# A change to a kernel

A Trainium2 kernel in raw Bass. Each change is traced through the code before it is run; then its result is given, and at the end why.

## The inputs

From the reference program:

~~~python
kernel_name = 'mk_recurrent_d2_jaxref_r8_e2d2df'
~~~

The reference program's inputs, by name, type and shape:

~~~text
L0_attn_x: float32 [2, 2048, 128]
L0_attn_Wq: float32 [128, 128]
L0_attn_bq: float32 [128]
L0_attn_Wk: float32 [128, 128]
L0_attn_bk: float32 [128]
L0_attn_Wv: float32 [128, 128]
L0_attn_bv: float32 [128]
L0_attn_Wo: float32 [128, 128]
L0_attn_bo: float32 [128]
L0_attn_rw: float32 [16, 8, 64]
L0_ffn_Wg: float32 [128, 8]
L0_ffn_W1: float32 [8, 128, 256]
L0_ffn_b1: float32 [8, 256]
L0_ffn_W2: float32 [8, 256, 128]
L0_ffn_b2: float32 [8, 128]
L1_attn_rope_cos: float32 [508, 4]
L1_attn_rope_sin: float32 [508, 4]
L1_attn_wq: float32 [128, 128]
L1_attn_wk: float32 [128, 128]
L1_attn_wv: float32 [128, 128]
L1_attn_wo: float32 [128, 128]
L1_attn_q_norm_w: float32 [8]
L1_attn_k_norm_w: float32 [8]
L1_ffn_Wg: float32 [128, 8]
L1_ffn_bg: float32 [8]
L1_ffn_W1: float32 [8, 128, 512]
L1_ffn_W2: float32 [8, 512, 128]
~~~

## The kernel

This version passes the check below. Parts that the changes do not touch are left out, as marked.

~~~python
from contextlib import ExitStack
import concourse.bass as bass
from concourse import mybir
F32 = mybir.dt.float32
BF16 = mybir.dt.bfloat16
ALU = mybir.AluOpType
ACT = mybir.ActivationFunctionType
X_AXIS = mybir.AxisListType.X
P = 128
BATCH, SEQ, D = 2, 2048, 128
TOK = BATCH * SEQ
TILES = TOK // P
CHUNK = 512
CHUNKS = TOK // CHUNK
TPC = CHUNK // P
HEADS = 16
DK = D // HEADS
PAIRS = HEADS // 2
# ... lines 19 to 22 left out
PARTS = 3
# ... lines 24 to 33 left out
HEAD_ROWS = 64
SHIFT = 32
# ... lines 36 to 38 left out
def bc(ap, shape):
    return ap.to_broadcast(shape)
def stage_semaphores(k, ctx, stage, again=False):
    nc, taken = k.nc, []
    if not again:
        return lambda name: k.whole.enter_context(nc.semaphore(stage + name))
    def clear(failed, *_):
        if failed:
            return
        with nc.Block() as block:
            @block.gpsimd
            def _(pool):
                for semaphore in taken:
                    pool.sem_clear(semaphore)
    def sem(name):
        taken.append(ctx.enter_context(nc.semaphore(stage + name)))
        return taken[-1]
    ctx.push(clear)
    return sem
def constants(k, pool):
    cleared = k.cleared
    for ap, value in k.clear:
        pool.memset(ap, value).then_inc(k.rw_cleared, 1)
    pool.memset(k.ident[:, :], 0.0).then_inc(cleared, 1)
    pool.memset(k.identb[:, :], 0.0).then_inc(cleared, 1)
    pool.memset(k.ones[:, :], 1.0)
    pool.memset(k.before[:, :], 1.0).then_inc(cleared, 1)
# ... lines 66 to 75 stand in the diff
    for m in (k.ident, k.identb):
# ... lines 77 to 88 stand in the diff
    pool.wait_ge(cleared, n + 2)
    for e in range(EXPERTS):
        pool.memset(k.weight_rank[:, e:e + 1], float(EXPERTS - e))
    k.identities_cleared = n + 2
def normalise(k, tag, Wg, wait_gate, rows=None, load=None, x_dram=None):
    nc = k.nc
    x, xnT, bank = k.x, k.xnT, k.bank
    with ExitStack() as ctx:
        sem = stage_semaphores(k, ctx, f"{tag}_")
        xc = ctx.enter_context(nc.sbuf_tensor(f"{tag}_centred", [P, TILES, D], F32))
        sq = rows if rows is not None else ctx.enter_context(nc.sbuf_tensor(f"{tag}_squares", [P, TILES, D], F32))
        st = ctx.enter_context(nc.sbuf_tensor(f"{tag}_stats", [P, 5, TILES], F32))
        total, mean, var, root, rstd = (st[:, i, :] for i in range(5))
        summed, centred, squared, varred, rooted, scaled, normed, turned, evacuated = (
            sem(n) for n in ("summed", "centred", "squared", "varred", "rooted", "scaled", "normed",
                             "turned", "evacuated"))
        block = ctx.enter_context(nc.Block())
# ... lines 106 to 109 left out
            def _(sp):
                if x_dram is not None:
                    k.load_gate(sp)
                    x_tiles = x_dram.rearrange("b (t p) d -> p (b t) d", p=P)
                    for g in range(GROUPS):
                        sp.dma_start(x[:, tiles(g), :], x_tiles[:, tiles(g), :]).then_inc(k.x_in[g], 16)
                load(sp)
        @block.vector
        def _(dve):
            def centre(g):
                if x_dram is not None:
                    dve.wait_ge(k.x_in[g], 16)
                nc.vector.tensor_reduce(total[:, tiles(g)], x[:, tiles(g), :], X_AXIS, ALU.add).then_inc(summed, 1)
                dve.wait_ge(summed, 2 * g + 1)
                nc.vector.tensor_scalar(mean[:, tiles(g)], total[:, tiles(g)], 1.0 / D, None, ALU.mult).then_inc(summed, 1)
                dve.wait_ge(summed, 2 * g + 2)
                nc.vector.tensor_tensor(xc[:, tiles(g), :], x[:, tiles(g), :],
                                        bc(mean[:, tiles(g)].unsqueeze(2), [P, GT, D]), ALU.subtract).then_inc(centred, 1)
            def variance(g):
                dve.wait_ge(squared, g + 1)
                nc.vector.tensor_reduce(total[:, tiles(g)], sq[:, tiles(g), :], X_AXIS, ALU.add).then_inc(varred, 1)
                dve.wait_ge(varred, 2 * g + 1)
                nc.vector.tensor_scalar(var[:, tiles(g)], total[:, tiles(g)], 1.0 / D, LN_EPS, ALU.mult, ALU.add).then_inc(varred, 1)
                dve.wait_ge(rooted, g + 1)
                nc.vector.reciprocal(rstd[:, tiles(g)], root[:, tiles(g)]).then_inc(scaled, 1)
# ... lines 135 to 140 left out
        def _(pool):
            if x_dram is not None:
                constants(k, pool)
            for g in range(GROUPS):
                pool.wait_ge(scaled, g + 1)
                nc.gpsimd.tensor_tensor(sq[:, tiles(g), :], xc[:, tiles(g), :],
                                        bc(rstd[:, tiles(g)].unsqueeze(2), [P, GT, D]), ALU.mult).then_inc(normed, 1)
        @block.scalar
        def _(act):
            def square(g):
                act.wait_ge(centred, g + 1)
                nc.scalar.activation(sq[:, tiles(g), :], xc[:, tiles(g), :], ACT.Square).then_inc(squared, 1)
            def evacuate(g):
                for c in (2 * g, 2 * g + 1):
                    act.wait_ge(turned, c + 1)
                    nc.scalar.activation(xnT[:, c * CHUNK:(c + 1) * CHUNK], bank[:, 1 + c % 7, :], ACT.Copy).then_inc(evacuated, 1)
            square(0)
            for g in range(GROUPS):
                if g + 1 < GROUPS:
                    square(g + 1)
                act.wait_ge(varred, 2 * g + 2)
                nc.scalar.activation(root[:, tiles(g)], var[:, tiles(g)], ACT.Sqrt).then_inc(rooted, 1)
                if g:
                    evacuate(g - 1)
            evacuate(GROUPS - 1)
        @block.tensor
        def _(pe):
            if x_dram is not None:
                pe.wait_ge(k.cleared, k.identities_cleared)
            for g in range(GROUPS):
                pe.wait_ge(normed, g + 1)
                for c in (2 * g, 2 * g + 1):
                    if c >= 7:
                        pe.wait_ge(evacuated, c - 6)
                    for t in range(TPC):
                        mm = nc.tensor.transpose(bank[:, 1 + c % 7, t * P:(t + 1) * P], sq[:, c * TPC + t, :], k.ident[:, :])
                    mm.then_inc(turned, 1)
                if g == 0:
                    wait_gate(pe)
                for c in (2 * g, 2 * g + 1):
                    pe.wait_ge(evacuated, c + 1)
                    for t in range(c * TPC, (c + 1) * TPC):
                        nc.tensor.matmul(bank[:, LOGIT, t * EXPERTS:(t + 1) * EXPERTS], xnT[:, t * P:(t + 1) * P], Wg[:, :],
                                         start=True, stop=True)
def keys_and_routing(k, w, r0, rows, sorted_dram, qT, num_w, den_w, corrections):
    nc = k.nc
    xnT, bank = k.xnT, k.bank
    with ExitStack() as ctx:
        sem = stage_semaphores(k, ctx, "kr_", again=True)
        sb = lambda name, shape, dt=F32: ctx.enter_context(nc.sbuf_tensor(f"kr_{name}", shape, dt))
# ... lines 191 to 205 left out
        at = sb("at", [P, SLOT_TILES0])
# ... lines 207 to 209 left out
            sem(n) for n in ("cleared", "q_ready", "k_ready", "v_ready", "q_out", "k_out", "v_out", "feat_ready",
                             "feat_out", "kv_done", "kv_taken", "kvT_ready", "weights_out", "sums_ready", "sums_out",
                             "stepped", "exp_ready", "exped", "hot_ready", "counted", "slot_ready"))
        scattered = k.whole.enter_context(nc.semaphore("kr_scattered"))
        block = ctx.enter_context(nc.Block())
        COUNT_BANK, P_BANK, F_BANK, KV_BANK = 0, 1, 3, 7
        U = TILES // 2
# ... lines 217 to 220 left out
        def _(sp):
            k.load_late_weights(sp)
        @block.gpsimd
        def _(pool):
            pool.memset(v[:, :, :, 2 * DK + 1:32], 0.0).then_inc(cleared, 1)
            pool.memset(v[:, :, :, 2 * DK:2 * DK + 1], 1.0).then_inc(cleared, 1)
            pool.memset(eps[:, :], EPS).then_inc(cleared, 1)
            pool.memset(num_w[:, :, :, :], 0.0).then_inc(cleared, 1)
            pool.memset(den_w[:, :, :, :], 0.0).then_inc(cleared, 1)
            pool.wait_ge(k.zeros0_stored, 16 * ZERO_STORES)
            for i in range(2):
                pool.wait_ge(slot_ready, i + 1)
                for t in range(TILES):
                    pool.indirect_dma_start(sorted_dram, bass.IndirectOffsetOnAxis(ap=r0.slot[i][:, t:t + 1], axis=0),
                                            rows[:, t, :], None).then_inc(scattered, 16)
            pool.wait_ge(scattered, 16 * 2 * TILES)
        @block.tensor
        def _(pe):
# ... lines 239 to 290 left out
            for u in range(U):
                if u % 2 == 0 and u // 2 + 1 < CHUNKS:
                    project(u // 2 + 1)
                if u == 1:
                    pe.wait_ge(hot_ready, 1)
                    flat = mask[:, :, :].rearrange("p t e -> p (t e)")
# ... lines 297 to 339 left out
        def _(dve):
# ... lines 341 to 354 left out
            def weights(b):
                dve.wait_ge(kvT_ready, b + 1)
                turned = bank[:, COUNT_BANK, 2 * b * P:(2 * b + 2) * P].rearrange("p (j s e) -> p j s e", s=2, e=32)
# ... lines 358 to 360 left out
                for s in range(2):
                    cols = slice(2 * DK * s, 2 * DK * (s + 1))
# ... lines 363 to 472 left out
def sorted_pairs_of_experts(k, WB, r0, sorted_dram, made_dram):
    nc = k.nc
    bank = k.bank
    R = 3
    HB = HIDDEN0 // P
    FROM = (0, 4, 12, 24, 36, 48, 60, 68, SLOT_TILES0)
    NG = len(FROM) - 1
    NT = SLOT_TILES0 // TPC
    TR = 3
    with ExitStack() as ctx:
        sem = stage_semaphores(k, ctx, "ep_", again=True)
        sb = lambda name, shape, dt=F32: ctx.enter_context(nc.sbuf_tensor(f"ep_{name}", shape, dt))
# ... lines 485 to 491 left out
        block = ctx.enter_context(nc.Block())
        H_BANK, Y_BANK, T_BANK = 0, 3, 6
        dram_tiles = lambda d, g: d[FROM[g] * P:FROM[g + 1] * P, :].rearrange("(j p) d -> p j d", p=P)
        group = lambda g: slots[:, FROM[g]:FROM[g + 1], :]
        W2_AT, B1_AT, B2_AT = HIDDEN0, HIDDEN0 + HB * D, HIDDEN0 + HB * D + HB
        @block.sync
        def _(sp):
            for g in range(NG):
                sp.dma_start(group(g), dram_tiles(sorted_dram, g)).then_inc(x_in[g], 16)
            for g in range(NG):
                sp.wait_ge(y_out, FROM[g + 1])
                sp.dma_start(dram_tiles(made_dram, g), group(g)).then_inc(made_stored, 16)
            sp.wait_ge(made_stored, 16 * NG)
# ... lines 505 to 543 left out
        def _(dve):
            k.wait_late(dve)
            def fetch(j):
                at = dve.value_load(r0.weight_at[0:1, j:j + 1], min_val=0, max_val=(EXPERTS - 1) * STRIDE0)
                nc.vector.tensor_copy(wt[:, j % R, :], WB[:, bass.ds(at, STRIDE0)]).then_inc(w_ready, 1)
            for j in range(R - 1):
                fetch(j)
            for j in range(SLOT_TILES0):
                if j + R - 1 < SLOT_TILES0:
                    if j:
                        dve.wait_ge(y_out, j)
                    fetch(j + R - 1)
                dve.wait_ge(y_ready, j + 1)
                dve.wait_ge(x_turned, j // TPC + 1)
                nc.vector.tensor_tensor(slots[:, j, :], bank[:, Y_BANK + j % R, 0:D], wt[:, j % R, B2_AT:B2_AT + D], ALU.add).then_inc(y_out, 1)
        @block.scalar
        def _(act):
            def take(n):
                act.wait_ge(x_turned, n + 1)
                if n >= TR:
                    act.wait_ge(h_ready, (n - TR + 1) * TPC)
                nc.scalar.activation(slotsT[:, n % TR, :], bank[:, T_BANK + n % 2, :], ACT.Copy).then_inc(xT_out, 1)
            def relu(j):
                u = j % R
                act.wait_ge(h_ready, j + 1)
                if j >= R:
                    act.wait_ge(y_ready, j - R + 1)
                for i in range(HB):
                    nc.scalar.activation(hT[:, u, i * P:(i + 1) * P], bank[:, H_BANK + u, i * P:(i + 1) * P], ACT.Relu,
                                         bias=wt[:, u, B1_AT + i:B1_AT + i + 1]).then_inc(h_out, 1)
            take(0)
            take(1)
            relu(0)
            for j in range(SLOT_TILES0):
                if j % TPC == 1 and j // TPC + 2 < NT:
                    take(j // TPC + 2)
                if j + 1 < SLOT_TILES0:
                    relu(j + 1)
def queries_and_gate(k, w, r0, made_dram, qT, num_w, den_w, corrections, y):
    nc = k.nc
    bank = k.bank
    with ExitStack() as ctx:
        sem = stage_semaphores(k, ctx, "qg_", again=True)
        sb = lambda name, shape, dt=F32: ctx.enter_context(nc.sbuf_tensor(f"qg_{name}", shape, dt))
# ... lines 588 to 591 left out
        product = sb("product", [P, 2, CHUNK])
        gathered = [k.whole.enter_context(nc.semaphore(f"qg_gathered{n}")) for n in range(CHUNKS)]
        (feat_ready, feat_out, sums_ready, den_out, inverted, out_ready, s_ready, s_out, scaled, summed, gate_ready, gated, added) = (
            sem(n) for n in ("feat_ready", "feat_out", "sums_ready", "den_out", "inverted", "out_ready", "s_ready", "s_out",
                             "scaled", "summed", "gate_ready", "gated", "added"))
        block = ctx.enter_context(nc.Block())
        F_BANK, N_BANK, D_BANK, S_BANK = 0, 4, 6, 7
        @block.gpsimd
        def _(pool):
            for t in range(TILES):
                for i in range(2):
                    pool.indirect_dma_start(y[i][:, t, :], None, made_dram,
                                            bass.IndirectOffsetOnAxis(ap=r0.slot[i][:, t:t + 1], axis=0)).then_inc(gathered[t // TPC], 16)
        @block.tensor
        def _(pe):
# ... lines 607 to 615 left out
            def sums(n, s):
# ... lines 617 to 683 left out
        def _(dve):
# ... lines 685 to 705 left out
            def add(n):
                flat = lambda a: a[:, n * TPC:(n + 1) * TPC, :].rearrange("p t d -> p (t d)")
# ... lines 708 to 720 left out
PLACES = (((0, 0), (8, 0), (16, 1), (24, 1), (48, 0), (56, 2)),
          ((0, 0), (8, 1), (16, 0), (24, 1), (48, 2), (56, 0)))
LOADS = 2 * (len(PLACES[0]) + 1), 2 * len(PLACES[1])
SLOT_GROUPS = ((0, 13), (13, 26), (26, TILES), (TILES, SLOT_TILES))
def load_rows(k, eng, U, pair, i, done):
    to = (k.queries, k.keys)[i][pair % 2]
    b, p = divmod(pair, PAIRS)
    for h in range(2):
        of = slice(2 * DK * p + DK * h, 2 * DK * p + DK * (h + 1))
        for place, part in PLACES[i]:
            at = h * HEAD_ROWS + place
            eng.dma_start(to[at:at + DK, :], U[of, i, part, b * SEQ:(b + 1) * SEQ]).then_inc(done, 16)
        if i == 0:
            at = h * HEAD_ROWS + SHIFT
            eng.dma_start(to[at:at + PARTS, :], k.zeros[0:PARTS, :].bitcast(BF16)).then_inc(done, 16)
def route_and_operands(k, w, bg, rows, r, sorted_dram, slots_of, U, V):
    nc = k.nc
    bank, xnT = k.bank, k.xnT
    TG = 2
    COLS = TG * P
    NG = TOK // COLS
    GB = SEQ // COLS
    ROPED = TPC // TG
    R = 2
    QK = 2 * D
    with ExitStack() as ctx:
        sem = stage_semaphores(k, ctx, "ro_")
        sb = lambda name, shape, dt=F32: ctx.enter_context(nc.sbuf_tensor(f"ro_{name}", shape, dt))
# ... lines 749 to 756 left out
        at = sb("at", [P, SLOT_TILES])
# ... lines 758 to 775 left out
        block = ctx.enter_context(nc.Block())
        wide = [P, TILES, EXPERTS]
        NW = TILES * EXPERTS
        SUM_BANK, COUNT_BANK = 6, 7
# ... lines 780 to 785 left out
        turns = lambda g: g % GB >= GB - ROPED
        turned_until = lambda g: g // GB * ROPED + g % GB - (GB - ROPED) + 1
        @block.sync
        def _(sp):
            sp.wait_ge(scattered, 16 * TILES)
            for i, (a, b) in enumerate(SLOT_GROUPS):
                sp.dma_start(slots_of(a, b), sorted_dram[a * P:b * P, :].rearrange("(j p) d -> p j d", p=P)).then_inc(k.slots_in[i], 16)
        @block.gpsimd
        def _(pool):
            pool.wait_ge(k.zeros_stored, 16 * 8)
            pool.wait_ge(slot_ready, 1)
            for t in range(TILES):
                pool.indirect_dma_start(sorted_dram, bass.IndirectOffsetOnAxis(ap=r.slot[:, t:t + 1], axis=0),
                                        rows[:, t, :], None).then_inc(scattered, 16)
        @block.tensor
        def _(pe):
# ... lines 802 to 831 left out
            flat = hot[:, :, :].rearrange("p t e -> p (t e)")
# ... lines 833 to 883 left out
        def _(dve):
# ... lines 885 to 951 left out
            for i in range(2):
                for odd in range(2):
                    of = bc(norm[:, i * D + odd:i * D + DK:2].unsqueeze(1), [P, TPC, DK // 2])
# ... lines 955 to 1014 left out
def sorted_experts(k, tag, W1, W2, r, made_dram, slots_of, slotsT, U):
    nc = k.nc
    bank = k.bank
    HB = r.hidden // P
    R = 3
    with ExitStack() as ctx:
        sem = stage_semaphores(k, ctx, f"{tag}_")
        sb = lambda name, shape, dt=F32: ctx.enter_context(nc.sbuf_tensor(f"{tag}_{name}", shape, dt))
# ... lines 1023 to 1028 left out
        block = ctx.enter_context(nc.Block())
# ... lines 1030 to 1037 left out
        def _(sp):
            sp.wait_ge(rows_ready, 4)
            for pair in range(2):
                for i in range(2):
                    load_rows(k, sp, U, pair, i, (k.q_loaded, k.k_loaded)[i][pair])
            for a, b in SLOT_GROUPS:
                sp.wait_ge(y_out, b)
                sp.dma_start(made_dram[a * P:b * P, :].rearrange("(j p) d -> p j d", p=P), slots_of(a, b)).then_inc(k.made_stored, 16)
            sp.wait_ge(k.made_stored, 16 * len(SLOT_GROUPS))
# ... lines 1047 to 1088 left out
        def _(pool):
            for par in range(2):
                pool.memset(k.queries[par][:, :], 0.0).then_inc(rows_cleared, 1)
                pool.memset(k.keys[par][:, :], 0.0).then_inc(rows_cleared, 1)
                pool.memset(k.values[par][:, :, :, DK + 1:32], 0.0).then_inc(rows_cleared, 1)
                pool.memset(k.values[par][:, :, :, DK:DK + 1], 1.0).then_inc(rows_cleared, 1)
            pool.wait_ge(rows_cleared, 8)
            for par in range(2):
                pool.memset(k.keys[par][SHIFT:SHIFT + PARTS, :], 1.0).then_inc(rows_ready, 1)
                pool.memset(k.keys[par][HEAD_ROWS + SHIFT:HEAD_ROWS + SHIFT + PARTS, :], 1.0).then_inc(rows_ready, 1)
        @block.vector
        def _(dve):
            dve.wait_ge(k.experts_in, 32)
            for j in range(SLOT_TILES):
                u = j % R
                at = dve.value_load(r.weight_at[0:1, j:j + 1], min_val=0, max_val=(EXPERTS - 1) * r.hidden)
                if j >= R:
                    dve.wait_ge(y_ready, j - R + 1)
                nc.vector.tensor_copy(w1[:, u, :], W1[:, bass.ds(at, r.hidden)]).then_inc(w1_ready, 1)
                nc.vector.tensor_copy(w2[:, u, :], W2[:, bass.ds(at, HB * D)]).then_inc(w2_ready, 1)
        @block.scalar
        def _(act):
            def take(n):
# ... lines 1112 to 1114 left out
                cols = len(in_turn(n)) * P
                at = n % TR * CHUNK
                nc.scalar.activation(slotsT[:, at:at + cols], bank[:, T_BANK + n % T_BANKS, 0:cols], ACT.Copy).then_inc(xT_out, 1)
# ... lines 1118 to 1122 left out
            def keep(j):
                act.wait_ge(y_ready, j + 1)
                act.wait_ge(x_turned, j // TPC + 1)
                nc.scalar.activation(slot(j), bank[:, Y_BANK + j % R, 0:D], ACT.Copy).then_inc(y_out, 1)
            take(0)
            take(1)
            relu(0)
            for j in range(SLOT_TILES):
                if j % TPC == 1 and j // TPC + 2 < NT:
                    take(j // TPC + 2)
# ... lines 1133 to 1139 stand in the diff
    QC = SEQ // CHUNK
# ... lines 1141 to 1147 stand in the diff
    R = 3
    MR = 4 // WIDE
    S_BANK, M_BANK, O_BANK = 0, 3, 7
    PR = 16
# ... lines 1152 to 1159 stand in the diff
        sb = lambda name, shape, dt=F32: ctx.enter_context(nc.sbuf_tensor(f"at_{name}", shape, dt))
        queries, keys, values = k.queries, k.keys, k.values
        probs = k.shared[:, :].rearrange("p (n t) -> p n t", n=PR)
        tops = sb("tops", [P, 2, 2 * TPC, PER_TILE])
# ... lines 1164 to 1177 stand in the diff
        keys_of = lambda s: s // G * 2 + s % 2
        maximum_of = lambda a: (1 - head_of(a), a // (2 * QC), a // G * 2 % QC + a % 2)
        head_rows = lambda h: slice(h * HEAD_ROWS, (h + 1) * HEAD_ROWS)
        unit_bank = lambda u: M_BANK + u % MR * WIDE
# ... lines 1182 to 1201 stand in the diff
            def before_copy():
                pool.sem_inc(copy_allowed, 1)
            def load(pair):
                before_copy()
                for h in range(2):
                    at = pair * 2 * DK + h * DK
                    nc.gpsimd.tensor_copy(values[pair % 2][:, :, h, 0:DK], V[:, :, at:at + DK]).then_inc(v_loaded, 1)
            def parts(m):
                pool.wait_ge(neg_ready, m + 1)
                if m:
                    pool.wait_ge(shiftT_ready, m)
                of = lambda i: shift[:, :, :].rearrange("p t (h r) -> p h t r", h=2)[:, :, :, SHIFT + i]
# ... lines 1214 to 1216 left out
                nc.gpsimd.tensor_copy(of(0), src).then_inc(shift_step, 1)
                pool.wait_ge(shift_step, 4 * m + 1)
                nc.gpsimd.tensor_tensor(rest[0], src, of(0), ALU.subtract).then_inc(shift_step, 1)
                pool.wait_ge(shift_step, 4 * m + 2)
                before_copy()
                nc.gpsimd.tensor_copy(of(1), rest[0]).then_inc(shift_step, 1)
                pool.wait_ge(shift_step, 4 * m + 3)
                nc.gpsimd.tensor_tensor(rest[1], rest[0], of(1), ALU.subtract).then_inc(shift_step, 1)
# ... lines 1225 to 1238 stand in the diff
            for n in range(NCHUNKS):
# ... lines 1240 to 1247 stand in the diff
                    load(pair + 1)
                if pair >= NPAIRS - 2:
# ... lines 1250 to 1256 stand in the diff
            def free_bank(kind, n, s=0):
                turn = turn_of[kind, n, s]
                if turn >= R:
# ... lines 1260 to 1269 stand in the diff
                if a == 0 and c == 0:
                    for i, loaded in enumerate((q_loaded, k_loaded)):
                        pe.wait_ge(loaded[pair % 2], 16 * LOADS[i] * (pair // 2 + 1))
                u = m * UNITS + a // WIDE
                if a % WIDE == 0 and u >= MR:
                    pe.wait_ge(m_out, u - MR + 1)
                rows = head_rows(h)
                at = (c * TPC + qt) * P
                mm = nc.tensor.matmul(bank[:, unit_bank(u) + a % WIDE, :], queries[pair % 2][rows, at:at + P],
                                      keys[pair % 2][rows, kb * CHUNK:(kb + 1) * CHUNK], start=True, stop=True)
                if a % WIDE == WIDE - 1:
                    mm.then_inc(m_ready, 1)
            def shifts(m):
                pe.wait_ge(shift_ready, m + 1)
                free_bank("shifts", m)
                out = bank[:, bank_of("shifts", m), :].bitcast(BF16)
                for t in range(TPC):
                    mm = nc.tensor.transpose(out[:, t * P:(t + 1) * P], shift[:, t, :], k.identb[:, :])
                mm.then_inc(shiftT_ready, 1)
            def score(n, s):
                pair, c = divmod(n, QC)
                if s == 0:
                    pe.wait_ge(shift_in, 2 * (n + 1))
                free_bank("score", n, s)
                rows = head_rows(head_of(s))
                at = keys_of(s) * P
                nc.tensor.matmul(bank[:, bank_of("score", n, s), :], keys[pair % 2][rows, at:at + P],
                                 queries[pair % 2][rows, c * CHUNK:(c + 1) * CHUNK], start=True, stop=True).then_inc(s_ready, 1)
            def weigh(n, g, half):
                pair, c = divmod(n, QC)
                if g == 0 and half == 0:
                    if c == 0:
                        pe.wait_ge(v_loaded, 2 * (pair + 1))
                    if n:
                        pe.wait_ge(sums_out, n)
                pe.wait_ge(p_ready, n * S + G * g + 3 + half)
                kt = 2 * g + half
                for j in range(4):
                    q, h = divmod(j, 2)
                    s = G * g + 2 * h + half
                    mm = nc.tensor.matmul(bank[32 * j:32 * j + 32, O_BANK, 0:HALF], values[pair % 2][:, kt, h, :],
                                          probs[:, s % PR, q * HALF:(q + 1) * HALF], start=(kt == 0), stop=(kt == NK - 1),
# ... lines 1312 to 1325 stand in the diff
                maximum(1, a)
                if a == AHEAD // 2:
                    shifts(0)
                if a >= AHEAD - FIRST_SCORES:
                    score(0, a - (AHEAD - FIRST_SCORES))
            for n in range(NCHUNKS):
                last = n == NCHUNKS - 1
                ahead = (n + 1) * S + AHEAD
                for s in range(FIRST_SCORES, S if last else S + FIRST_SCORES):
                    score(n + s // S, s % S)
                    if ahead < NCHUNKS * S:
                        maximum(*divmod(ahead, S))
# ... lines 1338 to 1345 stand in the diff
                    if s % G == 3:
                        if g == 0:
                            weigh(n, g, 0)
# ... lines 1349 to 1355 stand in the diff
                act.wait_ge(shiftT_ready, m + 1)
                pair, c = divmod(m, QC)
                for h in range(2):
                    rows = slice(h * HEAD_ROWS + SHIFT, h * HEAD_ROWS + SHIFT + PARTS)
                    nc.scalar.activation(queries[pair % 2][rows, c * CHUNK:(c + 1) * CHUNK],
                                         bank[rows, bank_of("shifts", m), 0:HALF].bitcast(BF16), ACT.Copy).then_inc(shift_in, 1)
            def exponential(n, s):
                act.wait_ge(s_ready, n * S + s + 1)
                groups = n * (S // G) + s // G + 1 - PR // G
                if s % G == 0 and groups > 0:
                    act.wait_ge(p_used, groups)
                nc.scalar.activation(probs[:, s % PR, :], bank[:, bank_of("score", n, s), :], ACT.Exp).then_inc(p_ready, 1)
# ... lines 1368 to 1401 stand in the diff
                dve.wait_ge(m_out, (m + 1) * UNITS)
                nc.vector.tensor_reduce(neg[:, :], tops[:, m % 2], X_AXIS, ALU.max, negate=True).then_inc(neg_ready, 1)
            for m in range(NCHUNKS):
                for u in range(UNITS):
                    h, qt, kb = maximum_of(u * WIDE)
                    at = unit_bank(m * UNITS + u)
                    dve.wait_ge(m_ready, m * UNITS + u + 1)
                    nc.vector.tensor_reduce(tops[:, m % 2, h * TPC + qt, kb // WIDE:kb // WIDE + 1],
                                            bank[:, at:at + WIDE, :].rearrange("p b n -> p (b n)"), X_AXIS, ALU.max).then_inc(m_out, 1)
# ... lines 1411 to 1455 stand in the diff
                if n % 2 == 0:
                    act.wait_ge(r.gathered[n * TPC // GT], 16 * GT)
# ... lines 1458 to 1480 stand in the diff
            sp.wait_ge(k.stored, 16 * NG)
def build(nc, a, out):
    with ExitStack() as whole:
        def sb(ctx, name, shape, dt=F32):
            return ctx.enter_context(nc.sbuf_tensor(name, shape, dt))
        k, w = Core(), Core()
        k.nc = nc
        k.whole = whole
        k.bank = whole.enter_context(nc.psum_tensor("bank", [P, 8, CHUNK], F32))
        k.x = sb(whole, "x", [P, TILES, D])
        k.xnT = sb(whole, "xnT", [P, TOK])
# ... lines 1492 to 1498 stand in the diff
        w.woT = sb(whole, "woT", [P, D])
        w.norm_w = sb(whole, "norm_w", [P, 2, DK])
        w.cos = sb(whole, "cos", [P, TPC, DK // 2])
        w.sin = sb(whole, "sin", [P, TPC, DK // 2])
        w.Wg1 = sb(whole, "Wg1", [P, EXPERTS])
        w.bg1 = sb(whole, "bg1", [P, EXPERTS])
        early = whole.enter_context(nc.semaphore("early_weights_in"))
        late = whole.enter_context(nc.semaphore("late_weights_in"))
        g_rows = sb(whole, "g_rows", [P, TILES, D])
        k.before = sb(whole, "before", [P, P])
        k.zeros = sb(whole, "zeros", [P, SEQ // 2])
        k.number = sb(whole, "number", [P, SLOT_TILES0])
        k.tile_start = sb(whole, "tile_start", [P, TILES])
        k.zeros_ready = whole.enter_context(nc.semaphore("zeros_ready"))
        k.gate_in = whole.enter_context(nc.semaphore("block0_gate_in"))
        k.made_stored = whole.enter_context(nc.semaphore("made_stored"))
        k.stored = whole.enter_context(nc.semaphore("out_stored"))
        k.zeros_stored = whole.enter_context(nc.semaphore("zeros_stored"))
        sorted_dram = nc.dram_tensor("sorted_tokens", (SLOTS, D), F32).ap()
        made_dram = nc.dram_tensor("made_of_sorted", (SLOTS, D), F32).ap()
        k.zeros0_stored = whole.enter_context(nc.semaphore("zeros0_stored"))
# ... lines 1520 to 1522 left out
        r.gathered = [whole.enter_context(nc.semaphore(f"gathered{g}")) for g in range(GROUPS)]
        def gather(pool, t):
# ... lines 1525 to 1574 left out
        def load_weights(sp):
            sp.wait_ge(k.rw_cleared, len(k.clear))
            for to, of in early_loads:
                sp.dma_start(to, of).then_inc(early, 16)
# ... lines 1579 to 1585 left out
        def load_late_weights(sp):
            for to, of in late_loads:
                sp.dma_start(to, of).then_inc(late, 16)
# ... lines 1589 to 1593 left out
        k.cleared = whole.enter_context(nc.semaphore("constants_cleared"))
        k.rw_cleared = whole.enter_context(nc.semaphore("weights_cleared"))
        k.x_in = [whole.enter_context(nc.semaphore(f"x_in{g}")) for g in range(GROUPS)]
        normalise(k, "ln0", Wg0, lambda pe: pe.wait_ge(k.gate_in, 16), rows=g_rows, load=k.load_weights, x_dram=a["L0_attn_x"])
        keys_and_routing(k, w, r0, g_rows, sorted0_dram, qT, num_w, den_w, corrections)
        sorted_pairs_of_experts(k, WB, r0, sorted0_dram, made0_dram)
        queries_and_gate(k, w, r0, made0_dram, qT, num_w, den_w, corrections, [g_rows, y1])
# ... lines 1601 to 1604 left out
        k.experts_in = whole.enter_context(nc.semaphore("block1_experts_in"))
# ... lines 1606 to 1608 left out
        normalise(k, "ln1", w.Wg1, k.wait_late, rows=g_rows, load=load_experts)
        U = sb(whole, "operand_parts", [P, 2, PARTS, TOK], BF16)
        V = sb(whole, "attention_values", [P, SEQ // P, BATCH * D])
        more_slots = sb(whole, "more_slots", [P, SLOT_TILES - TILES, D])
        slots_of = lambda a, b: g_rows[:, a:b, :] if b <= TILES else more_slots[:, a - TILES:b - TILES, :]
        k.slots_in = [whole.enter_context(nc.semaphore(f"slots_in{i}")) for i in range(len(SLOT_GROUPS))]
        k.q_loaded, k.k_loaded = ([whole.enter_context(nc.semaphore(f"{n}_loaded{par}")) for par in range(2)] for n in ("q", "k"))
        route_and_operands(k, w, w.bg1, g_rows, r, sorted_dram, slots_of, U, V)
        k.queries = [sb(whole, f"queries{i}", [P, SEQ], BF16) for i in range(2)]
# ... lines 1618 to 1626 stand in the diff
    import concourse.bacc as _bacc
    from concourse import mybir as _mybir
    from concourse.bass_utils import run_bass_kernel_spmd as _run
    nc = _bacc.Bacc("TRN2", target_bir_lowering=False, num_devices=1)
    arrays, args = {}, {}
    for name, a in inputs.items():
# ... lines 1633 to 1635 left out
        elif name == "L0_ffn_b1":
# ... lines 1637 to 1639 left out
        args[name] = nc.dram_tensor(f"in_{name}_dram", a.shape, _mybir.dt.from_np(a.dtype), kind="ExternalInput").ap()
    out = nc.dram_tensor("out_dram", (BATCH, SEQ, D), F32, kind="ExternalOutput").ap()
    build(nc, args, out)
    r = _run(nc, [arrays], core_ids=[0])
    return r.results[0]["out_dram"]
~~~

## The check

Each version is built for the chip and then run in the instruction-level simulator with its race detector on. The run must end, and the outputs must be finite and agree with the reference within bounds. A version can fail by a data race, a semaphore race, a deadlock, NaN or inf, wrong values, a read of memory that it has not written, or a refusal by the build. The simulator fills memory that was never written with NaN and refuses most reads of bytes that still belong to an earlier tile.

## Change 1, to the kernel above

~~~diff
--- before.py
+++ after.py
@@ -66,10 +66,9 @@
     pool.memset(k.zeros[:, :], 0.0).then_inc(k.zeros_ready, 1)
     pool.iota(k.number[:, :], [[1, SLOT_TILES0]], base=0, channel_multiplier=0, allow_small_or_imprecise_dtypes=True)
     pool.iota(k.tile_start[:, :], [[P, TILES]], base=0, channel_multiplier=0, allow_small_or_imprecise_dtypes=True)
-    pool.memset(k.sum_columns[:, :], 0.0).then_inc(cleared, 1)
     pool.memset(k.pair_mask[:, :], 0.0).then_inc(cleared, 1)
     pool.memset(k.weight_rank[:, :], 0.0).then_inc(cleared, 1)
-    n = 6
+    n = 5
     pool.wait_ge(cleared, n)
     pool.affine_select(out=k.before[:, :], in_=k.before[:, :], compare_op=ALU.is_ge, fill=0.0, base=-1,
                        pattern=[[1, P]], channel_multiplier=-1)
@@ -77,12 +76,7 @@
         pool.affine_select(out=m[:, :], in_=m[:, :], compare_op=ALU.not_equal, fill=1.0, base=0,
                            pattern=[[-1, P]], channel_multiplier=1).then_inc(cleared, 1)
     n += 2
-    for group in range(4):
-        cols = k.sum_columns[:, 9 * group:9 * group + 9]
-        pool.affine_select(out=cols, in_=cols, compare_op=ALU.not_equal, fill=1.0, base=-32 * group,
-                           pattern=[[-1, 9]], channel_multiplier=1).then_inc(cleared, 1)
-        n += 1
-        pool.wait_ge(cleared, n)
+    pool.wait_ge(cleared, n)
     pool.memset(k.pair_mask[0:FEAT, 0:DK], 1.0).then_inc(cleared, 1)
     pool.wait_ge(cleared, n + 1)
     pool.memset(k.pair_mask[FEAT:P, DK:2 * DK], 1.0).then_inc(cleared, 1)
@@ -1133,7 +1127,20 @@
                 if j + 1 < SLOT_TILES:
                     relu(j + 1)
                 keep(j)
-def softmax_attention(k, U, V, attn, gather):
+def invert_sums(k, dve, pair):
+    dve.wait_ge(k.sums_in[pair % 2], 16 * 4 * (SEQ // CHUNK) * (pair // 2 + 1))
+    if pair >= 2:
+        dve.wait_ge(k.inv_stored[pair % 2], 16 * (pair // 2))
+    k.nc.vector.reciprocal(k.inverses[:, pair % 2, :], k.sums[:, pair % 2, :]).then_inc(k.inv_ready, 1)
+def store_inverses(k, sp, inverses_dram, pair):
+    sp.wait_ge(k.inv_ready, pair + 1)
+    sp.dma_start(inverses_dram[pair].rearrange("h (a i) -> (h a) i", i=32), k.inverses[:, pair % 2, :]).then_inc(k.inv_stored[pair % 2], 16)
+def load_inverses(k, sp, inverses_dram, scale_rows, pair):
+    b, p = divmod(pair, PAIRS)
+    for h in range(2):
+        to = 2 * DK * p + DK * h
+        sp.dma_start(scale_rows[to:to + DK, b * SEQ:(b + 1) * SEQ], inverses_dram[pair, h].partition_broadcast(DK)).then_inc(k.scales_in[b], 16)
+def softmax_attention(k, U, V, attnT, scale_rows, inverses_dram, gather):
     nc = k.nc
     bank = k.bank
     NK = SEQ // P
@@ -1141,7 +1148,7 @@
     NPAIRS = BATCH * PAIRS
     NCHUNKS = NPAIRS * QC
     S = 2 * NK
-    WIDE = 1
+    WIDE = 2
     PER_TILE = QC // WIDE
     UNITS = 2 * TPC * PER_TILE
     HALF = CHUNK // 2
@@ -1152,8 +1159,8 @@
     G = 4
     AHEAD = 16
     FIRST_SCORES = G
-    SUMS_AT, SHIFTS_AT, COPY_AT = 12, 28, 4
-    NSUMS = 2 * TPC * (DK + 1)
+    SHIFTS_AT, COPY_AT = 28, 4
+    SR = 2 * QC
     GATHERED = TILES // (2 * QC)
     with ExitStack() as ctx:
         sem = stage_semaphores(k, ctx, "at_")
@@ -1164,14 +1171,13 @@
         neg = sb("neg", [P, 2 * TPC])
         left = sb("left", [P, 2, 2 * TPC])
         shift = sb("shift", [P, TPC, P], BF16)
-        sumsT = sb("sumsT", [P, 2, HALF])
-        inv = sb("inv", [P, 2, QC * 2 * TPC])
-        sums_rows = sb("sums_rows", [P, 2, QC * NSUMS])
+        sumsT = sb("sumsT", [P, SR, HALF])
         (cleared, copy_allowed, v_loaded, m_ready, m_out, neg_ready, shift_step, shift_ready, shiftT_ready, shift_in, s_ready,
-         p_ready, p_used, sums_out, turned, sums_read, inv_ready, attn_out) = (
+         p_ready, p_used, sums_out) = (
             sem(n) for n in ("cleared", "copy_allowed", "v_loaded", "m_ready", "m_out", "neg_ready", "shift_step", "shift_ready",
-                             "shiftT_ready", "shift_in", "s_ready", "p_ready", "p_used", "sums_out", "turned", "sums_read", "inv_ready",
-                             "attn_out"))
+                             "shiftT_ready", "shift_in", "s_ready", "p_ready", "p_used", "sums_out"))
+        attn_in, sums_in, inv_ready = k.attn_in, k.sums_in, k.inv_ready
+        attn_until = lambda n: 16 * 4 * (n % (NCHUNKS // BATCH) // 2 + 1)
         q_loaded, k_loaded = k.q_loaded, k.k_loaded
         block = ctx.enter_context(nc.Block())
         head_of = lambda s: s // 2 % 2
@@ -1182,20 +1188,43 @@
         turns = [("shifts", 0, 0)]
         for n in range(NCHUNKS):
             for s in range(S):
-                if s == SUMS_AT and n:
-                    turns.append(("sums", n - 1, 0))
                 if s == SHIFTS_AT and n + 1 < NCHUNKS:
                     turns.append(("shifts", n + 1, 0))
                 turns.append(("score", n, s))
-        turns.append(("sums", NCHUNKS - 1, 0))
         turn_of = {of: i for i, of in enumerate(turns)}
         bank_of = lambda kind, n, s=0: S_BANK + turn_of[kind, n, s] % R
         @block.sync
         def _(sp):
-            for pair in range(2, NPAIRS):
-                sp.wait_ge(p_used, (pair - 1) * QC * S // G)
-                load_rows(k, sp, U, pair, 0, q_loaded[pair % 2])
-                load_rows(k, sp, U, pair, 1, k_loaded[pair % 2])
+            def place_sums(n):
+                pair, c = divmod(n, QC)
+                b, p = divmod(pair, PAIRS)
+                sp.wait_ge(sums_out, n + 1)
+                if pair >= 2 and c == 0:
+                    sp.wait_ge(inv_ready, pair - 1)
+                for j in range(4):
+                    q, h = divmod(j, 2)
+                    to = 2 * DK * p + DK * h
+                    at = b * SEQ + c * CHUNK + q * HALF
+                    sp.dma_start(attnT[to:to + DK, at:at + HALF], sumsT[32 * j:32 * j + DK, n % SR, :]).then_inc(attn_in[b][n % 2], 16)
+                    rows = h * HEAD_ROWS + (2 * c + q) * 8
+                    sp.dma_start(k.sums[rows:rows + 8, pair % 2, :],
+                                 sumsT[32 * j + DK:32 * j + DK + 1, n % SR, :].rearrange("o (a i) -> o a i", a=8)).then_inc(sums_in[pair % 2], 16)
+            for n in range(NCHUNKS):
+                pair, c = divmod(n, QC)
+                if c == 0 and 1 <= pair < NPAIRS - 1:
+                    sp.wait_ge(p_used, n * S // G)
+                    load_rows(k, sp, U, pair + 1, 0, q_loaded[(pair + 1) % 2])
+                    load_rows(k, sp, U, pair + 1, 1, k_loaded[(pair + 1) % 2])
+                place_sums(n)
+                if c == 2 and pair:
+                    store_inverses(k, sp, inverses_dram, pair - 1)
+                if n == (NPAIRS - 1) * QC:
+                    for par in range(2):
+                        sp.wait_ge(q_loaded[par], 16 * LOADS[0] * NPAIRS // 2)
+                        sp.wait_ge(k_loaded[par], 16 * LOADS[1] * NPAIRS // 2)
+                        sp.wait_ge(k.inv_stored[par], 16 * (NPAIRS // 2 - 1))
+                    for done in range(NPAIRS - 2):
+                        load_inverses(k, sp, inverses_dram, scale_rows, done)
         @block.gpsimd
         def _(pool):
             pool.memset(shift[:, :, :], 0.0).then_inc(cleared, 1)
@@ -1225,14 +1254,6 @@
                 pool.wait_ge(shift_step, 4 * m + 4)
                 before_copy()
                 nc.gpsimd.tensor_copy(of(2), rest[1]).then_inc(shift_ready, 1)
-            def normalise_sums(pair):
-                pool.wait_ge(sums_read, QC * (pair + 1))
-                pool.wait_ge(inv_ready, pair + 1)
-                of = sums_rows[:, pair % 2, :].rearrange("p (t h e) -> p t h e", h=2, e=DK + 1)
-                to = attn[:, :, pair * 2 * DK:(pair + 1) * 2 * DK]
-                nc.gpsimd.tensor_tensor(to.rearrange("p t (h e) -> p t h e", h=2), of[:, :, :, 0:DK],
-                                        bc(inv[:, pair % 2, :].rearrange("p (t h) -> p t h", h=2).unsqueeze(3), [P, NK, 2, DK]),
-                                        ALU.mult).then_inc(attn_out, 1)
             pool.wait_ge(cleared, 1)
             load(0)
             parts(0)
@@ -1240,8 +1261,6 @@
                 pair, c = divmod(n, QC)
                 if n + 1 < NCHUNKS:
                     parts(n + 1)
-                if c == 1 and pair:
-                    normalise_sums(pair - 1)
                 if c == 0 and pair + 1 < NPAIRS:
                     if pair:
                         pool.wait_ge(p_used, n * S // G)
@@ -1250,7 +1269,12 @@
                     first = (n - (NPAIRS - 2) * QC) * GATHERED
                     for t in range(first, first + GATHERED):
                         gather(pool, t)
-            normalise_sums(pair)
+            for par in range(2):
+                pool.wait_ge(attn_in[0][par], 16 * 4 * PAIRS * QC // 2)
+            pool.wait_ge(k.scales_in[0], 16 * 2 * PAIRS)
+            for c in range(QC):
+                of = slice(c * CHUNK, (c + 1) * CHUNK)
+                nc.gpsimd.tensor_tensor(attnT[:, of], attnT[:, of], scale_rows[:, of], ALU.mult).then_inc(k.attn_scaled, 1)
         @block.tensor
         def _(pe):
             pe.wait_ge(cleared, 1)
@@ -1260,10 +1284,8 @@
                     before, m, t = turns[turn - R]
                     if before == "score":
                         pe.wait_ge(p_ready, m * S + t + 1)
-                    elif before == "shifts":
+                    else:
                         pe.wait_ge(shift_in, 2 * (m + 1))
-                    else:
-                        pe.wait_ge(sums_read, m + 1)
             def maximum(m, a):
                 pair, c = divmod(m, QC)
                 h, qt, kb = maximum_of(a)
@@ -1312,14 +1334,6 @@
                                           tile_position=(0, 32 * j), skip_group_check=True)
                 if half == 1:
                     mm.then_inc(p_used, 1)
-            def transposed_sums(n):
-                pe.wait_ge(sums_out, n + 1)
-                free_bank("sums", n)
-                out = bank[:, bank_of("sums", n), 0:NSUMS].rearrange("p (q t e) -> p q t e", q=2, t=2)
-                for t in range(2):
-                    mm = nc.tensor.matmul(out[:, :, t, :], sumsT[:, n % 2, t * P:(t + 1) * P],
-                                          k.sum_columns[:, :].rearrange("p (q e) -> p q e", q=2), start=True, stop=True)
-                mm.then_inc(turned, 1)
             for a in range(S):
                 maximum(0, a)
             for a in range(AHEAD):
@@ -1338,8 +1352,6 @@
                         ahead += 1
                     if s == SHIFTS_AT - 1 and not last:
                         shifts(n + 1)
-                    if s == SUMS_AT - 1 and n:
-                        transposed_sums(n - 1)
                     g = s // G - 1
                     if s % G == 1 and g:
                         weigh(n, g, 0)
@@ -1349,7 +1361,6 @@
                         weigh(n, g, 1)
             for half in range(2):
                 weigh(n, S // G - 1, half)
-            transposed_sums(n)
         @block.scalar
         def _(act):
             def take_shifts(m):
@@ -1368,34 +1379,21 @@
             def take_sums(n):
                 act.wait_ge(p_used, (n + 1) * (S // G))
                 if n >= 2:
-                    act.wait_ge(turned, n - 1)
-                nc.scalar.activation(sumsT[:, n % 2, :], bank[:, O_BANK, 0:HALF], ACT.Copy).then_inc(sums_out, 1)
-            def read_sums(n):
-                act.wait_ge(turned, n + 1)
-                pair, c = divmod(n, QC)
-                if c == 0 and pair >= 2:
-                    act.wait_ge(attn_out, pair - 1)
-                nc.scalar.activation(sums_rows[:, pair % 2, c * NSUMS:(c + 1) * NSUMS], bank[:, bank_of("sums", n), 0:NSUMS], ACT.Copy).then_inc(sums_read, 1)
+                    act.wait_ge(attn_in[(n - 2) // (NCHUNKS // BATCH)][n % 2], attn_until(n - 2))
+                if n >= SR:
+                    act.wait_ge(inv_ready, (n - SR) // QC + 1)
+                nc.scalar.activation(sumsT[:, n % SR, :], bank[:, O_BANK, 0:HALF], ACT.Copy).then_inc(sums_out, 1)
             take_shifts(0)
             for n in range(NCHUNKS):
                 for s in range(S):
                     exponential(n, s)
                     if s == COPY_AT - 1 and n:
                         take_sums(n - 1)
-                    if s == SUMS_AT - 1 and n:
-                        read_sums(n - 1)
                     if s == SHIFTS_AT - 1 and n + 1 < NCHUNKS:
                         take_shifts(n + 1)
             take_sums(n)
-            read_sums(n)
         @block.vector
         def _(dve):
-            def invert(pair):
-                dve.wait_ge(sums_read, QC * (pair + 1))
-                if pair >= 2:
-                    dve.wait_ge(attn_out, pair - 1)
-                of = sums_rows[:, pair % 2, :].rearrange("p (t h e) -> p t h e", h=2, e=DK + 1)
-                nc.vector.reciprocal(inv[:, pair % 2, :].rearrange("p (t h) -> p t h", h=2), of[:, :, :, DK]).then_inc(inv_ready, 1)
             def negate(m):
                 if m:
                     dve.wait_ge(shift_ready, m)
@@ -1411,45 +1409,40 @@
                     if u == 0 and m:
                         negate(m - 1)
                     if u == 1 and m >= 3 + QC and (m - 3) % QC == 0:
-                        invert((m - 3) // QC - 1)
+                        invert_sums(k, dve, (m - 3) // QC - 1)
             negate(m)
-            for pair in range(NPAIRS - 1, NPAIRS):
-                invert(pair)
-def finish(k, w, attn, g_rows, r, out_dram):
+            invert_sums(k, dve, NPAIRS - 2)
+def finish(k, w, attnT, scale_rows, inverses_dram, g_rows, r, out_dram):
     nc = k.nc
     bank = k.bank
     GB = SEQ // CHUNK
     NG = BATCH * GB
-    R = 4
+    NPAIRS = BATCH * PAIRS
+    R = 8
     with ExitStack() as ctx:
         sem = stage_semaphores(k, ctx, "fin_")
         sb = lambda name, shape: ctx.enter_context(nc.sbuf_tensor(f"fin_{name}", shape, F32))
-        attnT = sb("attnT", [P, R, CHUNK])
-        product = sb("product", [P, R, CHUNK])
-        g_ready, turned, taken, projected, gated, added = (
-            sem(n) for n in ("g_ready", "turned", "taken", "projected", "gated", "added"))
+        product = sb("product", [P, 4, CHUNK])
+        g_ready, projected, gated, added = (sem(n) for n in ("g_ready", "projected", "gated", "added"))
         block = ctx.enter_context(nc.Block())
         out_tiles = out_dram.rearrange("b (t p) d -> p (b t) d", p=P)
         tiles = lambda n: range(n * TPC, (n + 1) * TPC)
         @block.tensor
         def _(pe):
-            for n in range(NG + 1):
-                if n < NG:
-                    if n >= R:
-                        pe.wait_ge(taken, n - R + 1)
-                    b, c = divmod(n, GB)
-                    for t in range(TPC):
-                        mm = nc.tensor.transpose(bank[:, n % R, t * P:(t + 1) * P], attn[:, c * TPC + t, b * D:(b + 1) * D], k.ident[:, :])
-                    mm.then_inc(turned, 1)
-                if n:
-                    m = n - 1
-                    pe.wait_ge(taken, m + 1)
-                    if m >= R:
-                        pe.wait_ge(gated, m - R + 1)
-                    for t in range(TPC):
-                        mm = nc.tensor.matmul(bank[:, R + m % R, t * P:(t + 1) * P], attnT[:, m % R, t * P:(t + 1) * P], w.woT[:, :],
-                                              start=True, stop=True)
-                    mm.then_inc(projected, 1)
+            for n in range(NG):
+                pe.wait_ge(k.attn_scaled, n + 1)
+                for t in range(TPC):
+                    at = n * CHUNK + t * P
+                    mm = nc.tensor.matmul(bank[:, n % R, t * P:(t + 1) * P], attnT[:, at:at + P], w.woT[:, :], start=True, stop=True)
+                mm.then_inc(projected, 1)
+        @block.gpsimd
+        def _(pool):
+            for par in range(2):
+                pool.wait_ge(k.attn_in[1][par], 16 * 4 * PAIRS * GB // 2)
+            pool.wait_ge(k.scales_in[1], 16 * 2 * PAIRS)
+            for n in range(GB, NG):
+                of = slice(n * CHUNK, (n + 1) * CHUNK)
+                nc.gpsimd.tensor_tensor(attnT[:, of], attnT[:, of], scale_rows[:, of], ALU.mult).then_inc(k.attn_scaled, 1)
         @block.scalar
         def _(act):
             for n in range(NG):
@@ -1458,23 +1451,27 @@
                 for t in tiles(n):
                     ins = nc.scalar.activation(g_rows[:, t, :], g_rows[:, t, :], ACT.Silu, scale=r.gate[:, t:t + 1])
                 ins.then_inc(g_ready, 1)
-                act.wait_ge(turned, n + 1)
-                if n >= R:
-                    act.wait_ge(projected, n - R + 1)
-                nc.scalar.activation(attnT[:, n % R, :], bank[:, n % R, :], ACT.Copy).then_inc(taken, 1)
         @block.vector
         def _(dve):
             flat = lambda a, n: a[:, n * TPC:(n + 1) * TPC, :].rearrange("p t d -> p (t d)")
             for n in range(NG):
+                if n == 1:
+                    invert_sums(k, dve, NPAIRS - 1)
                 dve.wait_ge(projected, n + 1)
                 dve.wait_ge(g_ready, n + 1)
-                if n >= R:
-                    dve.wait_ge(added, n - R + 1)
-                nc.vector.tensor_tensor(product[:, n % R, :], bank[:, R + n % R, :], flat(g_rows, n), ALU.mult).then_inc(gated, 1)
+                if n >= 4:
+                    dve.wait_ge(added, n - 3)
+                nc.vector.tensor_tensor(product[:, n % 4, :], bank[:, n % R, :], flat(g_rows, n), ALU.mult).then_inc(gated, 1)
                 dve.wait_ge(gated, n + 1)
-                nc.vector.tensor_tensor(flat(k.x, n), flat(k.x, n), product[:, n % R, :], ALU.add).then_inc(added, 1)
+                nc.vector.tensor_tensor(flat(k.x, n), flat(k.x, n), product[:, n % 4, :], ALU.add).then_inc(added, 1)
         @block.sync
         def _(sp):
+            store_inverses(k, sp, inverses_dram, NPAIRS - 2)
+            store_inverses(k, sp, inverses_dram, NPAIRS - 1)
+            for par in range(2):
+                sp.wait_ge(k.inv_stored[par], 16 * NPAIRS // 2)
+            for pair in range(NPAIRS - 2, NPAIRS):
+                load_inverses(k, sp, inverses_dram, scale_rows, pair)
             for n in range(NG):
                 sp.wait_ge(added, n + 1)
                 sp.dma_start(out_tiles[:, n * TPC:(n + 1) * TPC, :], k.x[:, n * TPC:(n + 1) * TPC, :]).then_inc(k.stored, 16)
@@ -1492,7 +1489,6 @@
         k.ident = sb(whole, "ident", [P, P])
         k.identb = sb(whole, "identb", [P, P], BF16)
         k.ones = sb(whole, "ones", [P, P])
-        k.sum_columns = sb(whole, "sum_columns", [P, 36])
         k.pair_mask = sb(whole, "pair_mask", [P, 2 * DK])
         k.weight_rank = sb(whole, "weight_rank", [P, EXPERTS])
         w.wqkv = sb(whole, "wqkv", [P, 3 * D])
@@ -1618,9 +1614,17 @@
         k.keys = [sb(whole, f"keys{i}", [P, SEQ], BF16) for i in range(2)]
         k.values = [sb(whole, f"values{i}", [P, SEQ // P, 2, 32]) for i in range(2)]
         sorted_experts(k, "ffn1", W11, W21, r, made_dram, slots_of, k.xnT, U)
-        attn = k.xnT[:, :].rearrange("p (t n) -> p t n", n=BATCH * D)
-        softmax_attention(k, U, V, attn, gather)
-        finish(k, w, attn, g_rows, r, out)
+        scale_rows = U[:, 0, 0:2, :].rearrange("p a t -> p (a t)").bitcast(F32)
+        inverses_dram = nc.dram_tensor("inverses_of_sums", (BATCH * PAIRS, 2, SEQ), F32).ap()
+        k.sums = sb(whole, "sums", [P, 2, 32])
+        k.inverses = sb(whole, "inverses", [P, 2, 32])
+        k.attn_in = [[whole.enter_context(nc.semaphore(f"attn_in{b}{par}")) for par in range(2)] for b in range(BATCH)]
+        k.sums_in, k.inv_stored, k.scales_in = ([whole.enter_context(nc.semaphore(f"{n}{par}")) for par in range(2)]
+                                                for n in ("sums_in", "inv_stored", "scales_in"))
+        k.inv_ready = whole.enter_context(nc.semaphore("inv_ready"))
+        k.attn_scaled = whole.enter_context(nc.semaphore("attn_scaled"))
+        softmax_attention(k, U, V, k.xnT, scale_rows, inverses_dram, gather)
+        finish(k, w, k.xnT, scale_rows, inverses_dram, g_rows, r, out)
 _TURNED = {"L1_attn_wq": "L1_attn_wqT", "L1_attn_wk": "L1_attn_wkT", "L1_attn_wv": "L1_attn_wvT", "L1_attn_wo": "L1_attn_woT"}
 def kernel(**inputs):
     import numpy as _np
~~~

### Trace

1. The diff in order.
   - `constants` drops `k.sum_columns` and its increments of `cleared`.
   - New helpers: `invert_sums`, `store_inverses`, `load_inverses`.
   - `WIDE` goes 1 to 2. `SUMS_AT` and `NSUMS` go. `SR` = 8 and `sumsT` gets 8 slots.
   - `turns` loses its "sums" entries.
   - SP gets `place_sums`, row loads, stores and loads of inverses. Pool loses `normalise_sums` and gains scaling of `attnT` columns. PE loses `transposed_sums`. ACT's `take_sums` gets new waits and `read_sums` goes.
   - DVE calls `invert_sums` in the loop and `invert_sums(k, dve, NPAIRS - 2)` after it.
   - `finish` drops its transposes, scales the second batch on Pool, inverts pair 15 on DVE at `n == 1`, and stores and loads the last inverses on SP.
   - `build` adds `k.sums`, `k.inverses`, the DRAM tensor, the semaphores, and `scale_rows` over `U`.

2. Constants. The increments before the first wait were 6 and one is gone, so `n = 5`. The two identities make 7, and `pool.wait_ge(cleared, n)` now follows them. Then n + 1 and n + 2 belong to the pair mask. The counts agree.

3. `WIDE = 2`. `MR` = 2, so `unit_bank(u)` gives 3 or 5, a unit covers banks 3-4 or 5-6, and `O_BANK` is 7. `PER_TILE` = 2 and `UNITS` = 2·4·2 = 16. `maximum_of` gives an even kb for even a and kb + 1 for the next a, so `kb // WIDE` is 0 or 1. PE waits `m_out >= u - MR + 1` at the even a. For u = 2 that is 1, after unit 0 was read. The reduction covers two neighbouring banks; the Trainium skill's advanced-details page says one instruction may read several PSUM banks. This closes.

4. `turns` now has scores and shifts only. `free_bank` waits `p_ready` or `shift_in` for the entry three turns back, which covers both kinds.

5. The `sumsT` slots. Chunk n uses n % 8.
   - For n = 8, `take_sums` waits `attn_in[0][0] >= 16*4*(6//2+1)` = 256, which is chunks 0, 2, 4 and 6. Chunk 8 cannot have been issued, because it needs `sums_out >= 9`, so the count has one meaning.
   - The row DMA's read of slot 0 is covered by `inv_ready >= 1`, since `invert_sums(0)` waits `sums_in[0] >= 256`, and pair 0 issues 4 chunks × 4 DMAs × 16 = 256.
   - Pair 2's DMAs into `k.sums` slot 0 wait `inv_ready >= 1`. This closes too.

6. Could this wait chain stop? DVE calls `invert_sums(p)` at m = 4p + 7. It needs chunk 4p + 3, copied in ACT's iteration 4p + 4, whereas m = 4p + 7 is needed for scores later than that. SP at n = 4p + 2 waits for pair p - 1, inverted at m = 4p + 3. For p = 1, SP at n = 6 waits for m = 7, u = 1 of DVE, whose wait on `sums_in[0]` needs only the DMAs of chunks 0..3, already issued. No cycle appears.

7. Row loads. At n = 4 SP waits `p_used >= 32`, the end of pair 0, then loads pair 2 into slot 0. At n = 56 it loads pair 15. At n = 60 it waits `q_loaded` and `k_loaded` for 8 loads of each parity, so the reads of `U` are complete before `scale_rows` is overwritten. `scale_rows` is 8192 BF16, or 4096 F32, per partition. `inv_stored` must reach 112 on each parity: the stores of pairs 0..13, the last at n = 58. Closes.

8. How many times is a pair inverted? The loop line is `if u == 1 and m >= 3 + QC and (m - 3) % QC == 0`, with argument `(m - 3) // QC - 1`.
   - First m = 7 gives pair 0, m = 11 gives 1, m = 35 gives 7, and the last, m = 63, gives 60 // 4 - 1 = 14.
   - So the loop covers pairs 0..14, fifteen increments of `inv_ready`. The old code agrees: after the loop it did only pair 15.
   - The new line after the loop is `invert_sums(k, dve, NPAIRS - 2)`, which is pair 14 again. Its waits, `sums_in[0] >= 2048` and `inv_stored[0] >= 112`, are both reachable, so it runs and takes `inv_ready` to 16.

9. Who relies on the number 16? In `finish`, SP runs `store_inverses(..., NPAIRS - 1)`, with `sp.wait_ge(k.inv_ready, pair + 1)` = 16. The duplicate already gave 16 before pair 15 was inverted. DVE inverts pair 15 only at `n == 1` in `finish`, after chunk 0's product and sum, and that is increment 17.
   - SP's DMA therefore reads `k.inverses[:, 1, :]`, still holding pair 13's values, with nothing ordering it against DVE's reciprocal into the same bytes.
   - Could DVE's own wait order them? `inv_stored[1] >= 16 * 7` = 112 is met by pairs 1, 3, ..., 13, so it does not cover pair 15's store.
   - Could `projected` help? Chunk 0 needs `attn_scaled >= 1`, raised in the earlier block by Pool; it does not depend on SP's store. The two accesses are unordered on every schedule.

10. The stores have the same doubling. At n = 62 (`c == 2`, pair 15) SP already runs `store_inverses(14)`, and `finish` stores 14 again. `inv_stored[0]` reaches 128 from the first, so the wait for `16 * NPAIRS // 2` = 128 does not cover the repeat, and the two stores to the same DRAM bytes are unordered. The Trainium skill's DMA page states that two DMAs are not ordered by queue, only by the completion semaphore. Also, the repeated reciprocal of pair 14 writes slot 0 while SP's store at n = 62 has only `inv_ready >= 15` as its gate, so those two are unordered as well.

11. The rest of `finish`. `attn_in[1][par]` reaches 16·4·16 = 1024, as waited. `scales_in[1]` reaches 256. Banks n % 8 with NG = 8 are each used once. `product` slot reuse waits `added >= n - 3`. These close. The stale pair 13 inverses would also scale pair 15 wrongly, giving finite but wrong numbers.

12. Weighing. Nothing points to a stop or a build refusal. The counts of `inv_ready` and `inv_stored` are off by one because pair 14 is handled twice, and this leaves unordered accesses to `k.inverses` and to the DRAM inverses. Wrong values would follow only at the end of the run; the race detector should meet the unordered accesses first. The increments of `inv_ready` all come from DVE in order, so a semaphore race on `inv_ready` is the less likely name. The forecast is a data race on `k.inverses`.

Verdict before the run: it fails with a data race (chance of passing: 4 in 100).

### Result

The version failed with a data race.

~~~text
RaceCondition: Single-core race (core 0)
READ(inverses) without proper synchronization with prior op WRITE(inverses) which is DVE instruction #1793, but this READ is only synchronized with DVE instructions through #1792. The current op is SDMA packets on HWDGE queue of SP (qSPDynamicHW) engines 0,1,2,3,4,5,6,7,8,9,10,11,12,13,14,15 (#1057 on engine 0).
Prior Instruction I-30235 : DVE Reciprocal wait:S[inv_stored0]>=112 out=[dt.float32@inverses_set:[[64, 128], [1, 32]]] in=[dt.float32@sums_set:[[64, 128], [1, 32]]]  update:S[inv_ready]++1
Current Instruction I-8986 :  SP DMACopy wait:S[inv_ready]>=15 out=[dt.float32@inverses_of_sums_set+57344:[[32, 128], [1, 32]]] in=[dt.float32@inverses_set:[[64, 128], [1, 32]]] queue=qSPDynamicHW mode=Copy oob_is_err=True cce_op=AluOpType.bypass single_packet=False ant_dge_precooked=True  update:S[inv_stored0]+=16
~~~

## Trying a fix

Step 10's last sentence found this race. The WRITE is DVE #1793, the repeated reciprocal of pair 14 (`inv_stored0` >= 112); the READ is its store at n = 62, gated by `inv_ready` >= 15. `invert_sums` and `store_inverses` must each handle pair 14 once.

~~~diff
--- before.py
+++ after.py
@@ -1412,5 +1412,4 @@
                         invert_sums(k, dve, (m - 3) // QC - 1)
             negate(m)
-            invert_sums(k, dve, NPAIRS - 2)
 def finish(k, w, attnT, scale_rows, inverses_dram, g_rows, r, out_dram):
     nc = k.nc
@@ -1467,5 +1466,4 @@
         @block.sync
         def _(sp):
-            store_inverses(k, sp, inverses_dram, NPAIRS - 2)
             store_inverses(k, sp, inverses_dram, NPAIRS - 1)
             for par in range(2):
~~~

`inv_ready` now reaches 15 at m = 63 and 16 only with pair 15 in `finish`, so each store follows its own reciprocal. `inv_stored` ends at 128 on both parities, exactly what SP waits for before loading pairs 14 and 15. DVE reaches pair 15 after chunk 0, which needs only the first batch, so no stop appears. No space is added. A fault that the early race hid remains the main risk. Chance of passing: 87 in 100.

The patched version passed the check.

The run confirms that pair 14 needs only one inversion and one store, and shows no second fault; the patched version was not run on a chip. The patch cures the fault and gives up neither an overlap nor a part of the change. The two deletions ran together, so neither is proven alone. The message showed only the `k.inverses` race; the second store's surplus increment follows from the code.

## Why change 1 failed

The rule, from the message and code, is that a read needs an order against every write of its bytes. A cumulative count gives that order only if it cannot reach the awaited value before the access in question is complete. Here the store at n = 62 waits `inv_ready` >= 15, which the first inversion of pair 14 gives, and the repeat waits `inv_stored[0]` >= 112, which the stores of pairs 0, 2, ..., 12 give. Neither wait orders the repeat against that store.

Before the change the loop inverted pairs 0..14, and the line after it only pair 15. Pool waited `inv_ready` >= pair + 1, and DVE waited `attn_out` before reusing an `inv` slot.

For the reported pair, the repeat writes the same values from unchanged sums. The surplus `inv_ready`, however, reaches 16 early and lets pair 15's store read pair 13's inverses before `n == 1`, so a chip could be harmed too (not run).

The trace in hindsight. The forecast was right. Step 8 decided it, by counting the loop's pairs 0..14 and finding the repeat; step 10 named the reported pair.

Step 10 is false in "has only `inv_ready >= 15` as its gate": `place_sums(62)` on the same queue first waits `sums_out` >= 63, which leads back through `shift_in` and `neg_ready` to `negate(63)`. The repeat comes after that and remains unordered, so the finding stands.

The failing run settles the race on slot 0. It does not show step 9's early store of pair 15 or step 10's second store to DRAM. The patched version has neither: `inv_ready` reaches 16 only by pair 15's inversion, and pair 14 is stored once, so `inv_stored[0]` ends at 128.

To carry over. When calls in a loop are moved and leftovers are handled after it, list the index of every call, and compare each cumulative semaphore's total with the value its waiters take to mean one particular item.
